# A change to a kernel

A Trainium2 kernel in raw Bass. Each change is traced through the code before it is run; then its result is given, and at the end why.

## The inputs

From the reference program:

~~~python
kernel_name = 'mk_xattn_ffn_d2_seqx_r4_0d88ba'
~~~

The reference program's inputs, by name, type and shape:

~~~text
x: float32 [16, 256, 256]
ctx_1024: float32 [16, 120, 256]
L0_ffn_w_gate: float32 [1024, 256]
L0_ffn_w_up: float32 [1024, 256]
L0_ffn_w_down: float32 [256, 1024]
L1_xattn_Wq1: float32 [256, 512]
L1_xattn_Wk1: float32 [256, 512]
L1_xattn_Wv1: float32 [256, 512]
L1_xattn_Wk2: float32 [256, 512]
L1_xattn_Wv2: float32 [256, 512]
L1_xattn_Wo: float32 [512, 256]
L1_xattn_bo: float32 [256]
L1_ffn_phi_w: float32 [2048, 256]
L1_ffn_phi_b: float32 [2048]
L1_ffn_expert_w: float32 [64, 256, 256]
L1_ffn_expert_b: float32 [64, 256]
~~~

## The kernel

This version passes the check below. Parts that the changes do not touch are left out, as marked.

~~~python
from contextlib import ExitStack
import concourse.bass as bass
from concourse import mybir
ALU = mybir.AluOpType
ACT = mybir.ActivationFunctionType
F32 = mybir.dt.float32
F16 = mybir.dt.float16
BF16 = mybir.dt.bfloat16
AX = mybir.AxisListType
P = 128
B, S, D = 16, 256, 256
T = B * S // P
DC = D // P
I = 120
INNER = 1024
HEADS, DH = 8, 64
HD = HEADS * DH
KEYS = S + I
NE, PS = 64, 32
SLOTS = NE * PS
LN_EPS = 1e-5
BIG = 1e30
ROUND = 12582912.0
BLK = 7
# ... lines 25 to 30 stand in the diff
    def did(self, ins):
        ins.then_inc(self.sem, 1)
        self.n = self.n + 1
    def seen(self):
        self.eng.wait_ge(self.sem, self.n)
    def then(self, ins):
        self.did(ins)
        self.seen()
    def rounds(self, start, i, each):
        self.n = start + i * each
def hold(eng, sem, value):
    eng.wait_ge(sem, value)
    eng.wait_ge(sem, 1)
def moments(own, dve, stats, mv, tmp):
    even, odd, mean, var = stats[:, :, 1], stats[:, :, 4], mv[:, :, 0], mv[:, :, 1]
    own.did(dve.tensor_tensor(mean, even, odd, ALU.add))
    own.did(dve.tensor_tensor(tmp, even, odd, ALU.subtract))
    own.then(dve.tensor_tensor(var, stats[:, :, 2], stats[:, :, 5], ALU.add))
    own.did(dve.tensor_scalar(mean, mean, 0.5, None, ALU.mult))
    own.then(dve.tensor_tensor(tmp, tmp, tmp, ALU.mult))
    own.then(dve.tensor_scalar(tmp, tmp, 0.25, None, ALU.mult))
    own.then(dve.scalar_tensor_tensor(out=var, in0=var, scalar=1.0 / D, in1=tmp, op0=ALU.mult, op1=ALU.add))
def pairs(eng, n, body):
    body(0, 0, 0, False)
    body(1, 1, 0, False)
    with eng.Fori(1, n // 2) as i:
        body(2 * i, 0, i, True)
        body(2 * i + 1, 1, i, True)
def staged(eng, n, *stages, unroll=2):
    deepest = max(lag for lag, _ in stages)
    head = -(-(deepest + unroll) // unroll) * unroll
    def static(j):
        for lag, body in stages:
            b = j - lag
            if 0 <= b < n:
                body(b, b % unroll, b // unroll, b >= unroll)
    for j in range(head):
        static(j)
    with eng.Fori(head // unroll, n // unroll) as i:
        for at in range(unroll):
            for lag, body in stages:
                body(unroll * i + (at - lag), (at - lag) % unroll, i + (at - lag) // unroll, True)
    for j in range(n, n + deepest):
        static(j)
def late(b, least):
    return not isinstance(b, int) or b >= least
def block_width(k):
    return min(BW, S - k * BW)
def program(nc, x, ctx, ctxT, w_gateT, w_upT, w_downT, wq1, wk1, wv1, wk2, wv2, wo, bo, phiT, phi_b,
            expert_w, expert_b, ident_c, lane_start_c, path_end_c, head_sel_c, consts, out, stop):
    cost_d = nc.dram_tensor("cost_d", [B, I, S], F32, kind="Internal").ap()
    path_d = nc.dram_tensor("path_d", [B, I, S], F32, kind="Internal").ap()
    with ExitStack() as top:
        resid = top.enter_context(nc.sbuf_tensor("resid", [P, T, D], F32))
# ... lines 85 to 91 left out
        align(nc, ps, resid, mv, stats, ident, roots, x_in, x, ctx, ctxT, ident_c, lane_start_c, path_end_c, cost_d, path_d)
        if stop != 1:
            ffn(nc, psum, resid, mv, stats, ident, roots, w_gateT, w_upT, w_downT)
        if stop not in (1, 2):
            attention(nc, psum, resid, mv, stats, ident, roots, ctxT, wq1, wk1, wv1, wk2, wv2, wo, bo, head_sel_c)
# ... lines 97 to 105 left out
def shift_lanes(dve, out, src, by):
    inside = [LANES - 1 if n == LANES - 1 else (n + by) % LANES for n in range(LANES)]
    return dve.stream_shuffle(out, src, [base + n for base in range(0, 32, LANES) for n in inside])
def rstd_root(act, roots, nth, var, root):
    var_ready, root_ready = roots
    act.wait_ge(var_ready, nth)
    act.activation(root, var, ACT.Sqrt).then_inc(root_ready, 1)
def rstd_of(own, dve, roots, nth, var, root, rstd, tmp):
    var_ready, root_ready = roots
    dve.tensor_scalar(var, var, LN_EPS, None, ALU.add).then_inc(var_ready, 1)
    dve.wait_ge(var_ready, nth)
    dve.wait_ge(root_ready, nth)
    own.then(dve.reciprocal(rstd, root))
    own.then(dve.tensor_tensor(tmp, rstd, rstd, ALU.mult))
    own.then(dve.tensor_tensor(tmp, tmp, var, ALU.mult))
    own.then(dve.tensor_scalar(tmp, tmp, -0.5, 1.5, ALU.mult, ALU.add))
    own.then(dve.tensor_tensor(rstd, rstd, tmp, ALU.mult))
def align(nc, ps, resid, mv, stats, ident, roots, x_in, x, ctx, ctxT, ident_c, lane_start_c, path_end_c, cost_d, path_d):
    with ExitStack() as c:
        def sb(name, shape, dt=F32):
            return c.enter_context(nc.sbuf_tensor(name, shape, dt))
        def sem(name):
            return c.enter_context(nc.semaphore(name))
        ones = sb("ones", [P, I])
        rstd = sb("rstd", [P, T])
        rtmp = sb("rtmp", [P, T])
        rroot = sb("rroot", [P, T])
# ... lines 133 to 143 stand in the diff
        cost = sb("cost", [P, STEPS, BW])
        acc = sb("acc", [P, STEPS + 1, BW + 1])
        row = sb("row", [P, 2, BW + 1])
        least = sb("least", [P, BW])
        pick = sb("pick", [P, STEPS, 2, BW], BF16)
        left = sb("left", [P, STEPS, BW + 1], BF16)
        tie = sb("tie", [P, STEPS, BW], BF16)
        marks = sb("marks", [P, 2, BW + 1])
        flow = sb("flow", [P, 2, BW + 2])
# ... lines 153 to 160 stand in the diff
            sem("dots_psum"), sem("aa_ready"), sem("d2_ready"), sem("root_ready"), sem("dist_ready"))
        cost_out, cost_in = [sem(f"cost_out{n}") for n in range(2)], sem("cost_in")
# ... lines 163 to 172 stand in the diff
                for q in range(4):
                    sp.dma_start(resid[:, 8 * q:8 * q + 8, :],
                                 x.rearrange("b (h p) d -> p (b h) d", p=P)[:, 8 * q:8 * q + 8, :]).then_inc(x_in, 16)
# ... lines 176 to 188 stand in the diff
                def store(b, par, r, again):
# ... lines 190 to 226 stand in the diff
                    for k in range(DC):
                        pe.matmul(dot_ps[par][0:I, 0:S], ctxTb[:, par, k, :], xnT[:, par, k, :],
                                  start=(k == 0), stop=(k == DC - 1))
                    for k in range(DC):
# ... lines 231 to 246 stand in the diff
                def transposed(b, par, r, again):
# ... lines 248 to 268 stand in the diff
                dve.memset(ones[:], 1.0).then_inc(ones_set, 1)
                dve.wait_ge(x_in, 64)
                for t in range(T):
                    own.did(dve.bn_stats(stats[:, t, :], resid[:, t, :]))
                own.seen()
                moments(own, dve, stats, mv, rtmp[:])
                rstd_of(own, dve, roots, 1, mv[:, :, 1], rroot[:], rstd[:], rtmp[:])
                start = own.n
                def normalise(b, par, r, again):
                    if again:
                        dve.wait_ge(xnT_psum, b - 1)
                    for h in range(2):
# ... lines 281 to 313 stand in the diff
                own.seen()
                dve.sem_inc(row_ready, 1)
                dve.wait_ge(cost_in, 16 * BLK)
                start = own.n
                def forth(s, par, first=False):
                    own.rounds(start, s, 2)
                    old, new = row[:, par], row[:, 1 - par]
                    if not first:
                        dve.wait_ge(row_saved, s)
                    dve.wait_ge(row_ready, s + 1)
                    own.did(dve.tensor_tensor(least[:], old[:, 1:], old[:, 0:BW], ALU.min))
# ... lines 325 to 335 stand in the diff
                dve.wait_ge(row_saved, STEPS + 1)
                own.did(dve.memset(left[:, :, 0:1], 1.0))
                own.then(dve.tensor_tensor(cost[:], above, lft, ALU.min))
                own.did(dve.tensor_tensor(dg_, diag, cost[:], ALU.is_le))
                own.then(dve.tensor_tensor(tie[:], above, lft, ALU.is_le))
                own.then(dve.tensor_tensor(up_, tie[:], dg_, ALU.is_gt))
                own.then(dve.tensor_tensor(lf_, up_, dg_, ALU.is_equal))
                own.did(dve.memset(flow[:], 0.0))
                own.did(dve.memset(marks[:], 0.0))
                own.did(dve.memset(edge[:], 0.0))
                own.seen()
                dve.tensor_tensor_scan(marks[:, 0, ::-1], left[:, STEPS - 1, :], inflow[:, ::-1], edge[:],
                                       ALU.mult, ALU.add).then_inc(mark_ready, 1)
                dve.wait_ge(mark_ready, 1)
                start = own.n
                def back(n, par, s):
                    own.rounds(start, n - 1, 3)
                    old, new = marks[:, 1 - par], marks[:, par]
                    own.did(dve.tensor_tensor(flow[:, :, 1:BW + 1], old[:, 1:].unsqueeze(1).to_broadcast([P, 2, BW]),
                                              pick[:, s + 1, :, :], ALU.mult))
                    own.then(shift_lanes(dve, edge[:], old[:, 0:1], -1))
                    own.then(dve.tensor_tensor(inflow[:], flow[:, 0, 0:BW + 1], flow[:, 1, 1:BW + 2], ALU.add))
                    dve.wait_ge(mark_saved, n)
# ... lines 359 to 369 stand in the diff
                    dve.tensor_tensor(both, both, xt_ps[par], ALU.add).then_inc(resid_ready, 1)
                    hold(dve, resid_ready, b + 1)
                    for h in range(2):
                        dve.bn_stats(stats[:, 2 * b + h, :], resid[:, 2 * b + h, :])
                pairs(dve, B, add)
def ffn(nc, psum, resid, mv, stats, ident, roots, w_gateT, w_upT, w_downT):
    KC = INNER // P
    with ExitStack() as c:
        def sb(name, shape, dt=F32):
            return c.enter_context(nc.sbuf_tensor(name, shape, dt))
        def sem(name):
            return c.enter_context(nc.semaphore(name))
        w_f = [sb(f"w{n}_f", [P, DC * INNER]) for n in range(3)]
        w_t = [sb(f"w{n}_t", [P, DC * INNER]) for n in range(3)]
        w_q = [sb(f"w{n}_q", [P, DC * INNER], BF16) for n in range(3)]
# ... lines 385 to 390 left out
        xn = sb("f_xn", [P, 2, D])
        xr = sb("f_xr", [P, 2, D])
        xq = sb("f_xq", [P, 2, D], BF16)
        xqT = sb("f_xqT", [P, 2, D], BF16)
# ... lines 395 to 417 left out
        down_ps = [psum[:, 6, 0:D], psum[:, 7, 0:D]]
        with nc.Block() as block:
# ... lines 420 to 425 left out
            def _(pool):
                def settle(b, par, r, again):
# ... lines 428 to 430 left out
                    pool.tensor_tensor(hq[:, par, :], hr[:, par, :], magic[:].to_broadcast([P, INNER]),
                                       ALU.subtract).then_inc(hq_ready, 1)
                pool.memset(magic[:], ROUND).then_inc(magic_set, 1)
                pool.wait_ge(magic_set, 1)
                pairs(pool, T, settle)
            @block.tensor
            def _(pe):
# ... lines 438 to 458 left out
                def narrow(b, par, r, again):
# ... lines 460 to 466 left out
                    for k in range(KC):
                        ins = pe.matmul(down_ps[par], hqT[:, par, k * P:(k + 1) * P], w_q[2][:, k * D:(k + 1) * D],
                                        start=(k == 0), stop=(k == KC - 1))
                    ins.then_inc(down_psum, 1)
                staged(pe, T, (0, widen), (1, narrow))
            @block.scalar
            def _(act):
                rstd_root(act, roots, 2, mv[:, :, 1], rroot[:])
                def first(b, par, r, again):
                    act.wait_ge(xq_psum, b + 1)
                    act.activation(xqT[:, par, :], xq_ps[:, 0:D], ACT.Copy).then_inc(xqT_ready, 1)
                    act.wait_ge(wide_psum, b + 1)
                    act.activation(silu[:, par, :], gate_ps, ACT.Silu, scale=ad[:, par, 0:1]).then_inc(silu_ready, 1)
                def second(b, par, r, again):
                    act.wait_ge(hq_psum, b + 1)
                    act.activation(hqT[:, par, :], hq_ps, ACT.Copy).then_inc(hqT_ready, 1)
                staged(act, T, (0, first), (1, second))
            @block.vector
            def _(dve):
                one, two = Steps(dve, a_steps), Steps(dve, b_steps)
                dve.memset(ones[:], 1.0).then_inc(w_ones, 1)
                dve.tensor_copy(identb[:], ident[:]).then_inc(setup, 1)
                for n in range(3):
                    dve.wait_ge(w_in[n], 16)
                    dve.tensor_reduce(wabs[:, n:n + 1], w_f[n][:], AX.X, ALU.add, apply_absolute_value=True).then_inc(setup, 1)
# ... lines 492 to 494 left out
                one.then(dve.tensor_scalar(wmean[:], psum[:, 7, 0:3], 1.0 / (D * INNER), 1e-5, ALU.mult, ALU.max))
                one.then(dve.reciprocal(wscale[:], wmean[:]))
                for n in range(3):
                    one.then(dve.tensor_scalar(w_t[n][:], w_f[n][:], wscale[:, n:n + 1], ROUND, ALU.mult, ALU.add))
                    one.then(dve.tensor_scalar(w_t[n][:], w_t[n][:], ROUND, -1.0, ALU.subtract, ALU.max))
                    dve.tensor_scalar(w_q[n][:], w_t[n][:], 1.0, None, ALU.min).then_inc(w_ready, 1)
                base = one.n
                def quantise(b, par, r, again):
                    one.rounds(base, b, 6)
                    one.then(dve.tensor_scalar(xn[:, par, :], resid[:, b, :], mv[:, b, 0:1], rstd[:, bass.ds(b, 1)],
                                               ALU.subtract, ALU.mult))
                    one.then(dve.tensor_reduce(amax[:, par, :], xn[:, par, :], AX.X, ALU.max, apply_absolute_value=True))
                    one.then(dve.tensor_scalar(amax[:, par, :], amax[:, par, :], 1e-5, 1.0 / 127.0, ALU.max, ALU.mult))
                    one.did(dve.reciprocal(aq[:, par, :], amax[:, par, :]))
# ... lines 509 to 511 left out
                    one.then(dve.tensor_scalar(xr[:, par, :], xn[:, par, :], aq[:, par, :], ROUND, ALU.mult, ALU.add))
                    if again:
                        dve.wait_ge(xq_psum, b - 1)
                    dve.tensor_scalar(xq[:, par, :], xr[:, par, :], ROUND, 127.0, ALU.subtract, ALU.min).then_inc(xq_ready, 1)
                def product(b, par, r, again):
                    two.rounds(0, b, 4)
# ... lines 518 to 523 left out
                    two.did(dve.reciprocal(hs[:, par, :], hmax[:, par, :]))
# ... lines 525 to 527 left out
                    dve.tensor_scalar(hr[:, par, :], h[:, par, :], hs[:, par, :], ROUND, ALU.mult, ALU.add).then_inc(hr_ready, 1)
                def add(b, par, r, again):
                    dve.wait_ge(down_psum, b + 1)
                    dve.scalar_tensor_tensor(out=resid[:, b, :], in0=down_ps[par], scalar=hd[:, par, :], in1=resid[:, b, :],
                                             op0=ALU.mult, op1=ALU.add).then_inc(resid_new, 1)
                    hold(dve, resid_new, b + 1)
                    dve.bn_stats(stats[:, b, :], resid[:, b, :])
                staged(dve, T, (0, quantise), (1, product), (2, add))
def attention(nc, psum, resid, mv, stats, ident, roots, ctxT, wq1, wk1, wv1, wk2, wv2, wo, bo, head_sel_c):
# ... lines 537 to 541 left out
    rows = [P, P, I]
    with ExitStack() as c:
        def sb(name, shape, dt=F32):
            return c.enter_context(nc.sbuf_tensor("t_" + name, shape, dt))
        def sem(name):
            return c.enter_context(nc.semaphore("t_" + name))
        w_f = [sb(f"w_f{n}", [P, DC, HD]) for n in range(5)]
        w_parts = [[sb(f"w_{n}_{part}", [P, DC, HD], F16) for part in "hl"] for n in range(5)]
        wo_sb = sb("wo", [P, HD // P, D])
        bo_sb = sb("bo", [P, 2, D])
# ... lines 552 to 555 left out
        xn = sb("xn", [P, 2, 2, D])
        xTh, xTl = sb("xTh", [P, DC, S], F16), sb("xTl", [P, DC, S], F16)
        ctxTb = sb("ctxTb", [P, 2, DC, I])
# ... lines 559 to 570 left out
        ctx_in = [sem(f"ctx_in{n}") for n in range(2)]
# ... lines 572 to 587 left out
        with nc.Block() as block:
            @block.sync
            def _(sp):
# ... lines 591 to 596 left out
                def load(b, par, r, again):
                    if again:
                        sp.wait_ge(cTl_ready, b - 1)
                    sp.dma_start(ctxTb[:, par], ctxT[b].rearrange("(c p) i -> p c i", p=P)).then_inc(ctx_in[par], 16)
                pairs(sp, B, load)
            @block.gpsimd
            def _(pool):
# ... lines 604 to 608 left out
                for n, (f, (high, low)) in enumerate(zip(w_f, w_parts)):
                    pool.wait_ge(weights_ready, 6 + n)
                    pool.tensor_tensor(low[:], f[:], high[:], ALU.subtract).then_inc(weights_ready, 1)
                def split_context(b, par, r, again):
# ... lines 613 to 615 left out
                    pool.tensor_tensor(cTl[:, par], ctxTb[:, par], cTh[:, par], ALU.subtract).then_inc(cTl_ready, 1)
                    pool.wait_ge(xn_ready, 2 * b + 2)
                    pool.tensor_tensor(resid[:, bass.ds(2 * b, 2), :], resid[:, bass.ds(2 * b, 2), :], bo_sb[:],
                                       ALU.add).then_inc(biased, 1)
                pairs(pool, B, split_context)
            @block.tensor
            def _(pe):
                pe.wait_ge(setup, 3)
                def turn(b, par, r, again):
                    pe.wait_ge(xn_ready, 2 * b + 2)
                    if late(b, 1):
                        pe.wait_ge(bank_free[0], 5 * b)
                    if late(b, 3):
                        pe.wait_ge(added, b - 2)
                    for h in range(2):
                        for k in range(DC):
                            ins = pe.transpose(bank[0][:, k * S + h * P:k * S + (h + 1) * P],
                                               xn[:, par, h, k * P:(k + 1) * P], ident[:])
                    ins.then_inc(xt_psum, 1)
# ... lines 635 to 669 left out
                def turn_output(b, par, r, again):
                    pe.wait_ge(o_ready, PAIRS * (b + 1))
                    for g in range(2):
                        pe.wait_ge(bank_free[g], 5 * (min(b + 3, B) if isinstance(b, int) else b + 3))
# ... lines 674 to 761 left out
            def _(act):
                rstd_root(act, roots, 3, mv[:, :, 1], rroot[:])
                def turned(b, par, r, again):
                    if again:
                        act.wait_ge(v_psum, KT * (b - 1))
                    act.wait_ge(ctx_in[par], 16 * (r + 1))
                    act.activation(cTh[:, par], ctxTb[:, par], ACT.Copy).then_inc(cTh_ready, 1)
                    act.wait_ge(xt_psum, b + 1)
                    act.activation(xTh[:].rearrange("p c s -> p (c s)"), bank[0], ACT.Copy).then_inc(xTh_ready, 1)
                def projected(b, par, r, again):
                    for n in range(2):
                        act.wait_ge(q_psum, 2 * b + n + 1)
                        act.activation(qh[:, par, 2 * n:2 * n + 2, :].rearrange("p m s -> p (m s)"), bank[1 - n],
                                       ACT.Copy, scale=1.0 / WS).then_inc(qh_ready, 1)
                    for m in range(HEADS // 2):
                        act.wait_ge(k_psum, 4 * b + m + 1)
                        act.activation(kh[:, par, m, :], bank[1 - m % 2][:, 0:KEYS], ACT.Copy, scale=1.0 / WS).then_inc(kh_ready, 1)
                    if late(b, 2):
                        act.wait_ge(pv_psum, PAIRS * (b - 1))
                    for j in range(KT):
                        act.wait_ge(v_psum, KT * b + j + 1)
                        act.activation(v[0:rows[j], par, j, :, 0:DH],
                                       bank[1 - j % 2][0:rows[j], :].rearrange("p (h d) -> p h d", d=DH),
                                       ACT.Copy, scale=1.0 / WS).then_inc(bank_free[1 - j % 2], 1)
                def turned_output(b, par, r, again):
                    for n in range(2):
                        act.wait_ge(oT_psum, 2 * b + n + 1)
                        act.activation(oT[:, 2 * n:2 * n + 2, :].rearrange("p m s -> p (m s)"), bank[n], ACT.Copy).then_inc(oT_ready, 1)
# ... lines 790 to 799 left out
                def shifted(b, par, r, again):
                    act.wait_ge(shift_psum, b + 1)
                    act.activation(shiftT[:, par, :], shift_ps, ACT.Copy).then_inc(shiftT_ready, 1)
# ... lines 803 to 805 left out
            def _(dve):
# ... lines 807 to 813 left out
                def normalise(b, par, r, again):
                    if again:
                        dve.wait_ge(xt_psum, b - 1)
                    for h in range(2):
                        dve.tensor_scalar(xn[:, par, h, :], resid[:, 2 * b + h, :], mv[:, 2 * b + h, 0:1],
                                          rstd[:, bass.ds(2 * b + h, 1)], ALU.subtract, ALU.mult).then_inc(xn_ready, 1)
                def less(out, psum_of, high):
                    return dve.scalar_tensor_tensor(out=out, in0=psum_of, scalar=1.0 / WS, in1=high, op0=ALU.mult, op1=ALU.subtract)
                def low_x(b, par, r, again):
                    dve.wait_ge(xTh_ready, b + 1)
                    flat = [x[:].rearrange("p c s -> p (c s)") for x in (xTh, xTl)]
                    dve.tensor_tensor(flat[1], bank[0], flat[0], ALU.subtract).then_inc(xTl_ready, 1)
# ... lines 826 to 840 left out
                def split(b, par, r, again):
# ... lines 842 to 846 left out
                    dve.scalar_tensor_tensor(out=shift[:, par, :, HEADS:], in0=top[:, par], scalar=-1.0,
                                             in1=shift[:, par, :, 0:HEADS], op0=ALU.mult, op1=ALU.subtract).then_inc(shift_ready, 1)
                def normal(p):
                    def body(b, par, r, again):
                        dve.wait_ge(pv_psum, PAIRS * b + p + 1)
                        dve.reciprocal(rsum[:, p % 2, :], pv_ps[:, :, DH]).then_inc(rsum_ready, 1)
# ... lines 853 to 855 left out
                        for u in range(2):
                            ins = dve.tensor_tensor(o[:, par, :, (2 * p + u) * DH:(2 * p + u + 1) * DH],
# ... lines 858 to 861 left out
                def add(b, par, r, again):
# ... lines 863 to 865 left out
                    dve.tensor_tensor(both, both, bank[0], ALU.add).then_inc(added, 1)
# ... lines 867 to 874 left out
def moe(nc, psum, resid, mv, stats, ident, roots, phiT, phi_b, expert_w, expert_b, consts, out):
# ... lines 876 to 884 left out
    with ExitStack() as outer:
        def sb(name, shape, dt=F32):
            return outer.enter_context(nc.sbuf_tensor("m_" + name, shape, dt))
        def sem(name):
            return outer.enter_context(nc.semaphore("m_" + name))
# ... lines 890 to 914 left out
        with nc.Block() as block:
            @block.sync
            def _(sp):
# ... lines 918 to 920 left out
                def store(b, par, r, again):
                    sp.wait_ge(y_added, 2 * b + 2)
                    sp.dma_start(rows[:, bass.ds(GT * b, GT), :], resid[:, bass.ds(GT * b, GT), :]).then_inc(stored, 16)
# ... lines 924 to 926 left out
            def _(pe):
# ... lines 928 to 954 left out
                def sums(b, par, r, again):
# ... lines 956 to 964 left out
            def _(act):
# ... lines 966 to 973 left out
                def high(s):
                    def body(b, par, r, again):
# ... lines 976 to 978 left out
                        act.activation(ch[:, s % 4, :], e[:, par, s, :], ACT.Copy).then_inc(ch_ready, 1)
# ... lines 980 to 985 left out
            def _(pool):
                def low(s):
                    def body(b, par, r, again):
                        pool.wait_ge(ch_ready, ST * b + s + 1)
                        pool.tensor_tensor(cl[:, s % 4, :], e[:, par, s, :], ch[:, s % 4, :], ALU.subtract).then_inc(cl_ready, 1)
# ... lines 991 to 993 left out
            def _(dve):
                dve.wait_ge(c_in, 32)
                dve.tensor_copy(selC[:], selC_f[:]).then_inc(selC_ready, 1)
                def accumulate(s):
                    def body(b, par, r, again):
# ... lines 999 to 1006 left out
                        ins = dve.tensor_tensor(total[:, s % 2, :], before, e[:, par, s, :], ALU.add)
                        ins.then_inc(tot_ready, 2 if s == 1 else 1)
                    return body
                def normalise(s):
                    def body(b, par, r, again):
                        if s == 0:
                            dve.wait_ge(inv_ready, b + 1)
                        dve.tensor_tensor(e[:, par, s, :], e[:, par, s, :], inv[:, par, :], ALU.mult).then_inc(norm_ready, 1)
                    return body
                def invert(b, par, r, again):
                    dve.wait_ge(sum_psum, b + 1)
                    dve.reciprocal(inv[:, par, :], sum_ps).then_inc(inv_ready, 1)
                def add(b, par, r, again):
                    dve.wait_ge(y_step, ST * (b + 1))
                    for t in range(2):
                        both = resid[:, bass.ds(GT * b + 2 * t, 2), :]
                        dve.tensor_tensor(both, both, y_ps[:, par, 2 * t:2 * t + 2, :], ALU.add).then_inc(y_added, 1)
# ... lines 1024 to 1027 left out
def gather_slots(nc, psum, resid, mv, stats, ident, roots, phiT, phi_b, expert_w, expert_b, consts,
                 xTh, xTl, ph, pl, shiftC, phib_col, yh, yl, PHI, Q, QS, QE, ST, EP):
    with ExitStack() as c:
        def sb(name, shape, dt=F32):
            return c.enter_context(nc.sbuf_tensor("g_" + name, shape, dt))
        def sem(name):
            return c.enter_context(nc.semaphore("g_" + name))
        slots_in = sb("slots_in", [P, DC, SLOTS])
        cmax = sb("cmax", [P, T, Q, PS])
        with ExitStack() as c1:
# ... lines 1038 to 1071 left out
            with nc.Block() as block:
# ... lines 1073 to 1082 left out
                def _(pe):
                    def turn(b, par, r, again):
                        pe.wait_ge(xn_ready, b + 1)
                        if again:
                            pe.wait_ge(xTl_ready, b - 1)
                        for k in range(DC):
                            ins = pe.transpose(x_ps[par][:, k * P:(k + 1) * P], xn[:, par, k * P:(k + 1) * P], ident[:])
                        ins.then_inc(x_psum, 1)
# ... lines 1091 to 1095 left out
                    with pe.Fori(0, Q) as q:
# ... lines 1097 to 1112 left out
                        def gather(t, slot, r, again):
                            u = T * q + t
                            pe.wait_ge(dl_ready, u + 1)
                            if not late(t, 1):
                                pe.wait_ge(slot_taken, 2 * q + 1)
                            first, last = isinstance(t, int) and t == 0, isinstance(t, int) and t == T - 1
                            for k in range(DC):
                                high = xh[:, t, k * P:(k + 1) * P]
                                pe.matmul(slot_ps[k], high, dh[:, slot, :], start=first, stop=False, skip_group_check=True)
                                pe.matmul(slot_ps[k], high, dl[:, slot, :], start=False, stop=False, skip_group_check=True)
                                ins = pe.matmul(slot_ps[k], xl[:, t, k * P:(k + 1) * P], dh[:, slot, :], start=False, stop=last,
                                                skip_group_check=True)
                            ins.then_inc(slot_psum, 1)
# ... lines 1126 to 1131 left out
                def _(act):
                    rstd_root(act, roots, 4, mv[:, :, 1], rroot[:])
                    def highs(b, par, r, again):
                        hold(act, xn_ready, b + 1)
                        act.activation(xh[:, b, :], xn[:, par, :], ACT.Copy).then_inc(xh_ready, 1)
                        hold(act, x_psum, b + 1)
                        act.activation(xTh[:, :, bass.ds(b * P, P)], x_ps[par].rearrange("p (c t) -> p c t", c=DC),
                                       ACT.Copy).then_inc(xTh_ready, 1)
                    pairs(act, T, highs)
                    with act.Fori(0, Q) as q:
                        def take_tops(t, slot, r, again):
                            act.wait_ge(spT_psum, T * q + t + 1)
                            act.activation(spT[:, slot % 2, :], spT_ps[0:2 * QE, 0:P], ACT.Copy).then_inc(spT_ready, 1)
# ... lines 1145 to 1150 left out
                        def high(t, slot, r, again):
# ... lines 1152 to 1155 left out
                            act.activation(dh[:, slot, :], e[:, slot, :], ACT.Copy).then_inc(dh_ready, 1)
                        staged(act, T, (0, take_tops), (0, exponential), (1, high), unroll=4)
                @block.gpsimd
                def _(pool):
                    with pool.Fori(0, Q) as q:
# ... lines 1161 to 1167 left out
                        def low(t, slot, r, again):
                            pool.wait_ge(dh_ready, T * q + t + 1)
                            pool.tensor_tensor(dl[:, slot, :], e[:, slot, :], dh[:, slot, :], ALU.subtract).then_inc(dl_ready, 1)
                        staged(pool, T, (0, product), (1, low), unroll=4)
                @block.vector
                def _(dve):
# ... lines 1174 to 1179 left out
                    def parts(b, par, r, again):
# ... lines 1181 to 1184 left out
                        dve.tensor_scalar(xn[:, par, :], resid[:, b, :], mv[:, b, 0:1], rstd[:, bass.ds(b, 1)],
                                          ALU.subtract, ALU.mult).then_inc(xn_ready, 1)
                    def lows(b, par, r, again):
                        dve.wait_ge(xh_ready, b + 1)
                        dve.tensor_tensor(xl[:, b, :], xn[:, par, :], xh[:, b, :], ALU.subtract).then_inc(xl_ready, 1)
                        dve.wait_ge(xTh_ready, b + 1)
                        toks = bass.ds(b * P, P)
                        dve.tensor_tensor(xTl[:, :, toks], x_ps[par].rearrange("p (c t) -> p c t", c=DC), xTh[:, :, toks],
                                          ALU.subtract).then_inc(xTl_ready, 1)
# ... lines 1194 to 1196 left out
                    for k in range(DC):
                        own.then(dve.tensor_scalar(ph[:, k, :], phi_f[:, k, :], PHI, None, ALU.mult))
                        dve.scalar_tensor_tensor(out=pl[:, k, :], in0=phi_f[:, k, :], scalar=PHI, in1=ph[:, k, :],
                                                 op0=ALU.mult, op1=ALU.subtract).then_inc(phi_ready, 1)
# ... lines 1201 to 1207 left out
                    with dve.Fori(0, Q) as q:
                        def tops(t, slot, r, again):
# ... lines 1210 to 1221 left out
                            dve.scalar_tensor_tensor(out=sp_[:, par, QE:], in0=top[:, par, :], scalar=-1.0,
                                                     in1=sp_[:, par, 0:QE], op0=ALU.mult, op1=ALU.subtract).then_inc(sp_ready, 1)
                        def sums(t, slot, r, again):
# ... lines 1225 to 1227 left out
                            dve.tensor_reduce(esum[:, par, :], e[:, slot, :].rearrange("p (n s) -> p n s", s=PS),
                                              AX.X, ALU.add).then_inc(esum_ready, 1)
# ... lines 1230 to 1232 left out
                            dve.reciprocal(einv[:, par, :], esum[:, par, :]).then_inc(einv_ready, 1)
                        staged(dve, T, (0, tops), (1, sums), unroll=4)
                        for k in range(DC):
                            dve.wait_ge(slot_psum, T * (q + 1))
                            dve.tensor_copy(slots_in[:, k, bass.ds(q * QS, QS)], slot_ps[k]).then_inc(slot_taken, 1)
        experts(nc, psum, ident, roots, slots_in, cmax, expert_w, expert_b, consts, shiftC, yh, yl, Q, ST, EP)
def experts(nc, psum, ident, roots, slots_in, cmax, expert_w, expert_b, consts, shiftC, yh, yl, Q, ST, EP):
    RING = 4
    with ExitStack() as c:
        def sb(name, shape, dt=F32):
            return c.enter_context(nc.sbuf_tensor("x_" + name, shape, dt))
        def sem(name):
            return c.enter_context(nc.semaphore("x_" + name))
# ... lines 1246 to 1267 left out
        with nc.Block() as block:
            @block.sync
            def _(sp):
                sp.dma_start(esel[:], consts["esel"]).then_inc(b_in, 16)
                def load(s, slot, r, again):
                    if late(s, RING):
                        sp.wait_ge(y_psum, s - RING + 1)
                    sp.dma_start(bias[:, slot, :], expert_b[bass.ds(EP * s, EP), :]).then_inc(w_in[slot], 16)
# ... lines 1276 to 1279 left out
            def _(pe):
                pe.wait_ge(setup, 1)
                def turn(s, par, r, again):
                    pe.wait_ge(copied, s + 1)
                    if again:
                        pe.wait_ge(clipped, s - 1)
                    for k in range(DC):
                        ins = pe.transpose(bank[par][:, k * P:(k + 1) * P], xT[:, par, k, :], ident[:])
                    ins.then_inc(slot_psum, 1)
# ... lines 1289 to 1317 left out
            def _(act):
                def copy(s, par, r, again):
                    if again:
                        act.wait_ge(slot_psum, s - 1)
                    act.activation(xT[:, par], slots_in[:, :, bass.ds(s * P, P)], ACT.Copy).then_inc(copied, 1)
                pairs(act, ST, copy)
                def take(t, par, r, again):
                    hold(act, cs_psum, t + 1)
                    for n in range(2):
                        act.activation(shiftC[:, bass.ds((2 * t + n) * P, P)],
                                       psum[:, 2 + par, :].bitcast(BF16)[n * 2 * PS:(n + 1) * 2 * PS, 0:P],
                                       ACT.Copy).then_inc(cs_taken, 1)
# ... lines 1330 to 1336 left out
                def turned(s, par, r, again):
# ... lines 1338 to 1340 left out
                    act.activation(thT[:, par, :], bank[4 + par], ACT.Copy).then_inc(thT_ready, 1)
                def take_y(s, par, r, again):
# ... lines 1343 to 1345 left out
                    act.activation(y[:, par, :], bank[6 + par], ACT.Copy).then_inc(y_ready, 1)
                staged(act, ST, (0, tanh), (0, turned), (1, take_y))
            @block.vector
            def _(dve):
# ... lines 1350 to 1353 left out
                dve.scalar_tensor_tensor(out=cs[:, :, PS:], in0=cm[:], scalar=-1.0, in1=cs[:, :, 0:PS],
                                         op0=ALU.mult, op1=ALU.subtract).then_inc(cs_ready, 1)
# ... lines 1356 to 1364 left out
                def normalise(s, par, r, again):
                    if again:
                        dve.wait_ge(th_ready, s - 1)
                    dve.tensor_scalar(a[:, par, :], slots[:, s, :], smv[:, s, 0:1], rstd[:, bass.ds(s, 1)],
                                      ALU.subtract, ALU.mult).then_inc(a_ready, 1)
                def parts(s, par, r, again):
# ... lines 1371 to 1373 left out
                    dve.tensor_tensor(yl[:, s, :], y[:, par, :], yh[:, s, :], ALU.subtract).then_inc(yl_ready, 1)
# ... lines 1375 to 1413 left out
~~~

## The check

Each version is built for the chip and then run in the instruction-level simulator with its race detector on. The run must end, and the outputs must be finite and agree with the reference within bounds. A version can fail by a data race, a semaphore race, a deadlock, NaN or inf, wrong values, a read of memory that it has not written, or a refusal by the build. The simulator fills memory that was never written with NaN and refuses most reads of bytes that still belong to an earlier tile.

## Change 1, to the kernel above

~~~diff
--- before.py
+++ after.py
@@ -25,6 +25,7 @@
 BW = 37
 LANES = 8
 STEPS = I + BLK - 1
+UNROLL = 6
 class Steps:
     def __init__(self, eng, sem):
         self.eng, self.sem, self.n = eng, sem, 0
@@ -133,11 +134,11 @@
         xn = sb("xn", [P, 2, 2, D])
         xnT = sb("xnT", [P, 2, DC, S])
         xsq = sb("xsq", [P, 2, DC, S])
-        ctxb = sb("ctxb", [P, 2, D])
+        ctx_all = sb("ctx_all", [I, B, D])
         ctxTb = sb("ctxTb", [P, 2, DC, I])
-        csq = sb("csq", [P, D])
-        scr = sb("scr", [P, 2, S])
-        aa = sb("aa", [P, 2])
+        csq = sb("csq", [I, D])
+        scr = sb("scr", [P, 3, S])
+        aa = sb("aa", [I, B])
         d2 = sb("d2", [P, 2, S])
         root = sb("root", [P, 2, S])
         dist = sb("dist", [P, 2, S])
@@ -153,8 +154,10 @@
         inflow = sb("inflow", [P, BW + 1])
         edge = sb("edge", [P, 1])
         path = sb("path", [P, STEPS, BW])
-        maskb = sb("maskb", [P, 2, S])
-        consts_in, ctx_in, start_in = sem("consts_in"), [sem(f"ctx_in{n}") for n in range(2)], sem("start_in")
+        masks = sb("masks", [I, B, S])
+        QB = B // 4
+        consts_in, start_in, ctx_in = sem("consts_in"), sem("start_in"), sem("ctx_in")
+        ctxT_in = [sem(f"ctxT_in{n}") for n in range(2)]
         ones_set, cost_set = sem("ones_set"), sem("cost_set")
         xn_ready, xnT_psum, xnT_ready = sem("xn_ready"), sem("xnT_psum"), sem("xnT_ready")
         dots_psum, aa_ready, d2_ready, root_ready, dist_ready = (
@@ -163,10 +166,24 @@
         row_ready, row_saved, mark_ready, mark_saved = (
             sem("row_ready"), sem("row_saved"), sem("mark_ready"), sem("mark_saved"))
         path_out, mask_in, gathered, resid_ready = (
-            sem("path_out"), [sem(f"mask_in{n}") for n in range(2)], sem("gathered"), sem("resid_ready"))
-        dve_steps = sem("dve_steps")
+            sem("path_out"), [sem(f"mask_in{n}") for n in range(4)], sem("gathered"), sem("resid_ready"))
+        dve_steps, sum_steps, newton_steps = sem("dve_steps"), sem("sum_steps"), sem("newton_steps")
         xt_ps = [ps[0], ps[1]]
         dot_ps = [ps[2], ps[3]]
+        def skewed_costs(eng, half):
+            eng.wait_ge(cost_set, 1)
+            for par in range(2):
+                eng.wait_ge(cost_out[par], 16 * B // 2)
+            for k in range(half, BLK, 2):
+                w = block_width(k)
+                eng.dma_start(cost[BLK - 1 - k:P:LANES, k:k + I, 0:w],
+                              cost_d[:, :, k * BW:k * BW + w]).then_inc(cost_in, 16)
+        def store_paths(eng, half):
+            eng.wait_ge(mark_saved, STEPS)
+            for k in range(half, BLK, 2):
+                w = block_width(k)
+                eng.dma_start(path_d[:, :, k * BW:k * BW + w],
+                              path[BLK - 1 - k:P:LANES, k:k + I, 0:w]).then_inc(path_out, 16)
         with nc.Block() as block:
             @block.sync
             def _(sp):
@@ -176,13 +193,18 @@
                 sp.dma_start(ident[:], ident_c).then_inc(consts_in, 16)
                 sp.dma_start(row[:, 0, 0:1], lane_start_c).then_inc(start_in, 16)
                 sp.dma_start(inflow[:], path_end_c).then_inc(start_in, 16)
+                sp.dma_start(ctx_all[:], ctx.rearrange("b i d -> i b d")).then_inc(ctx_in, 16)
                 def load(b, par, r, again):
                     if again:
                         sp.wait_ge(dots_psum, b - 1)
-                        sp.wait_ge(aa_ready, b - 1)
-                    sp.dma_start(ctxb[0:I, par, :], ctx[b]).then_inc(ctx_in[par], 16)
-                    sp.dma_start(ctxTb[:, par], ctxT[b].rearrange("(c p) i -> p c i", p=P)).then_inc(ctx_in[par], 16)
+                    sp.dma_start(ctxTb[:, par], ctxT[b].rearrange("(c p) i -> p c i", p=P)).then_inc(ctxT_in[par], 16)
                 pairs(sp, B, load)
+                skewed_costs(sp, 0)
+                store_paths(sp, 0)
+                sp.wait_ge(path_out, 16 * BLK)
+                for n in range(4):
+                    sp.dma_start(masks[:, QB * n:QB * (n + 1), :],
+                                 path_d[QB * n:QB * (n + 1)].rearrange("b i s -> i b s")).then_inc(mask_in[n], 16)
             @block.gpsimd
             def _(pool):
                 pool.memset(cost[:], BIG).then_inc(cost_set, 1)
@@ -190,37 +212,19 @@
                     pool.wait_ge(dist_ready, b + 1)
                     pool.dma_start(cost_d[b], dist[0:I, par, :]).then_inc(cost_out[par], 16)
                 pairs(pool, B, store)
-                pool.wait_ge(cost_set, 1)
-                for par in range(2):
-                    pool.wait_ge(cost_out[par], 16 * B // 2)
-                for k in range(BLK):
-                    w = block_width(k)
-                    pool.dma_start(cost[BLK - 1 - k:P:LANES, k:k + I, 0:w],
-                                   cost_d[:, :, k * BW:k * BW + w]).then_inc(cost_in, 16)
-                pool.wait_ge(mark_saved, STEPS)
-                for k in range(BLK):
-                    w = block_width(k)
-                    pool.dma_start(path_d[:, :, k * BW:k * BW + w],
-                                   path[BLK - 1 - k:P:LANES, k:k + I, 0:w]).then_inc(path_out, 16)
-                pool.wait_ge(path_out, 16 * BLK)
-                def masks(b, par, r, again):
-                    if again:
-                        pool.wait_ge(gathered, b - 1)
-                    pool.dma_start(maskb[0:I, par, :], path_d[b]).then_inc(mask_in[par], 16)
-                    pool.dma_start(ctxb[0:I, par, :], ctx[b]).then_inc(mask_in[par], 16)
-                pairs(pool, B, masks)
             @block.tensor
             def _(pe):
                 pe.wait_ge(consts_in, 16)
                 pe.wait_ge(ones_set, 1)
-                def products(b, par, r, again):
+                def turn(b, par, r, again):
                     pe.wait_ge(xn_ready, 2 * b + 2)
                     for h in range(2):
                         for k in range(DC):
                             ins = pe.transpose(xt_ps[par][:, k * S + h * P:k * S + (h + 1) * P],
                                                xn[:, par, h, k * P:(k + 1) * P], ident[:])
                     ins.then_inc(xnT_psum, 1)
-                    pe.wait_ge(ctx_in[par], (r + 1) * 32)
+                def products(b, par, r, again):
+                    pe.wait_ge(ctxT_in[par], (r + 1) * 16)
                     pe.wait_ge(xnT_ready, (b + 1) * 2)
                     if again:
                         pe.wait_ge(d2_ready, b - 1)
@@ -231,16 +235,16 @@
                         ins = pe.matmul(dot_ps[par][0:I, S:2 * S], ones[:], xsq[:, par, k, :],
                                         start=(k == 0), stop=(k == DC - 1))
                     ins.then_inc(dots_psum, 1)
-                pairs(pe, B, products)
-                def gather(b, par, r, again):
-                    pe.wait_ge(mask_in[par], (r + 1) * 32)
-                    if again:
+                staged(pe, B, (0, turn), (1, products))
+                for b in range(B):
+                    if b % QB == 0:
+                        pe.wait_ge(mask_in[b // QB], 16)
+                    if b >= 2:
                         pe.wait_ge(resid_ready, b - 1)
                     for h in range(2):
-                        ins = pe.matmul(xt_ps[par][:, h * D:(h + 1) * D], maskb[0:I, par, h * P:(h + 1) * P],
-                                        ctxb[0:I, par, :], start=True, stop=True)
+                        ins = pe.matmul(xt_ps[b % 2][:, h * D:(h + 1) * D], masks[:, b, h * P:(h + 1) * P],
+                                        ctx_all[:, b, :], start=True, stop=True)
                     ins.then_inc(gathered, 1)
-                pairs(pe, B, gather)
             @block.scalar
             def _(act):
                 rstd_root(act, roots, 1, mv[:, :, 1], rroot[:])
@@ -248,21 +252,24 @@
                     act.wait_ge(xnT_psum, b + 1)
                     act.activation(xnT[:, par].rearrange("p c s -> p (c s)"), xt_ps[par], ACT.Copy).then_inc(xnT_ready, 1)
                     act.activation(xsq[:, par].rearrange("p c s -> p (c s)"), xt_ps[par], ACT.Square).then_inc(xnT_ready, 1)
+                def square_root(b, par, r, again):
+                    if again:
+                        act.wait_ge(dist_ready, b - 1)
                     act.wait_ge(d2_ready, b + 1)
                     act.activation(root[0:I, par, :], d2[0:I, par, :], ACT.Sqrt).then_inc(root_ready, 1)
-                pairs(act, B, transposed)
+                staged(act, B, (0, transposed), (1, square_root))
+                skewed_costs(act, 1)
                 act.wait_ge(row_ready, 1)
                 act.activation(acc[:, 0, :], row[:, 0, :], ACT.Copy).then_inc(row_saved, 1)
-                with act.Fori(0, STEPS // 2) as i:
-                    for par in range(2):
-                        act.wait_ge(row_ready, 2 * i + par + 2)
-                        act.activation(acc[:, 2 * i + par + 1, :], row[:, 1 - par, :], ACT.Copy).then_inc(row_saved, 1)
-                def save_marks(n, par):
-                    act.wait_ge(mark_ready, n + 1)
-                    act.activation(path[:, STEPS - 1 - n, :], marks[:, par, 1:], ACT.Copy).then_inc(mark_saved, 1)
-                with act.Fori(0, STEPS // 2) as i:
-                    save_marks(2 * i, 0)
-                    save_marks(2 * i + 1, 1)
+                with act.Fori(0, STEPS // UNROLL) as i:
+                    for n in range(UNROLL):
+                        act.wait_ge(row_ready, UNROLL * i + n + 2)
+                        act.activation(acc[:, UNROLL * i + n + 1, :], row[:, 1 - n % 2, :], ACT.Copy).then_inc(row_saved, 1)
+                with act.Fori(0, STEPS // UNROLL) as i:
+                    for n in range(UNROLL):
+                        act.wait_ge(mark_ready, UNROLL * i + n + 1)
+                        act.activation(path[:, STEPS - 1 - n - UNROLL * i, :], marks[:, n % 2, 1:], ACT.Copy).then_inc(mark_saved, 1)
+                store_paths(act, 1)
             @block.vector
             def _(dve):
                 own = Steps(dve, dve_steps)
@@ -281,33 +288,37 @@
                         t = 2 * b + h
                         dve.tensor_scalar(xn[:, par, h, :], resid[:, t, :], mv[:, t, 0:1], rstd[:, bass.ds(t, 1)],
                                           ALU.subtract, ALU.mult).then_inc(xn_ready, 1)
+                sums, newton = Steps(dve, sum_steps), Steps(dve, newton_steps)
+                dve.wait_ge(ctx_in, 16)
+                for b in range(B):
+                    if b:
+                        dve.wait_ge(aa_ready, b)
+                    dve.tensor_tensor_reduce(csq[:], ctx_all[:, b, :], ctx_all[:, b, :], 1.0, 0.0,
+                                             ALU.mult, ALU.add, aa[:, b:b + 1]).then_inc(aa_ready, 1)
+                dve.wait_ge(aa_ready, B)
+                def squares(b, par, rnd, again):
+                    sums.rounds(0, b, 2)
+                    dve.wait_ge(dots_psum, b + 1)
+                    s = scr[0:I, 0, :]
+                    sums.then(dve.tensor_scalar(s, dot_ps[par][0:I, S:2 * S], aa[:, bass.ds(b, 1)], None, ALU.add))
+                    sums.then(dve.scalar_tensor_tensor(out=s, in0=dot_ps[par][0:I, 0:S], scalar=-2.0, in1=s,
+                                                       op0=ALU.mult, op1=ALU.add))
+                    dve.tensor_scalar(d2[0:I, par, :], s, 0.0, None, ALU.max).then_inc(d2_ready, 1)
                 def distances(b, par, rnd, again):
-                    own.rounds(start, b, 7)
-                    dve.wait_ge(ctx_in[par], (rnd + 1) * 32)
-                    dve.tensor_tensor_reduce(csq[0:I, :], ctxb[0:I, par, :], ctxb[0:I, par, :], 1.0, 0.0,
-                                             ALU.mult, ALU.add, aa[0:I, par:par + 1]).then_inc(aa_ready, 1)
-                    dve.wait_ge(aa_ready, b + 1)
-                    dve.wait_ge(dots_psum, b + 1)
-                    d, r, s, y = (d2[0:I, par, :], root[0:I, par, :], scr[0:I, 0, :], scr[0:I, 1, :])
-                    own.then(dve.tensor_scalar(s, dot_ps[par][0:I, S:2 * S], aa[0:I, par:par + 1], None, ALU.add))
-                    own.then(dve.scalar_tensor_tensor(out=s, in0=dot_ps[par][0:I, 0:S], scalar=-2.0, in1=s,
-                                                      op0=ALU.mult, op1=ALU.add))
-                    dve.tensor_scalar(d, s, 0.0, None, ALU.max).then_inc(d2_ready, 1)
+                    newton.rounds(0, b, 5)
+                    d, r, s, y = (d2[0:I, par, :], root[0:I, par, :], scr[0:I, 1, :], scr[0:I, 2, :])
                     dve.wait_ge(d2_ready, b + 1)
                     dve.wait_ge(root_ready, b + 1)
-                    own.then(dve.tensor_tensor(s, r, r, ALU.mult))
-                    own.did(dve.tensor_tensor(s, d, s, ALU.subtract))
-                    own.then(dve.tensor_scalar(y, r, 1e-18, 2.0, ALU.max, ALU.mult))
-                    own.then(dve.reciprocal(y, y))
-                    own.then(dve.tensor_tensor(s, s, y, ALU.mult))
+                    newton.did(dve.tensor_tensor(s, r, r, ALU.mult))
+                    newton.then(dve.tensor_scalar(y, r, 1e-18, 2.0, ALU.max, ALU.mult))
+                    newton.did(dve.tensor_tensor(s, d, s, ALU.subtract))
+                    newton.then(dve.reciprocal(y, y))
+                    newton.then(dve.tensor_tensor(s, s, y, ALU.mult))
                     if again:
                         dve.wait_ge(cost_out[par], 16 * rnd)
                     dve.tensor_tensor(dist[0:I, par, :], r, s, ALU.add).then_inc(dist_ready, 1)
-                def batch(b, par, r, again):
-                    normalise(b, par, r, again)
-                    distances(b, par, r, again)
-                pairs(dve, B, batch)
-                own.rounds(start, B, 7)
+                staged(dve, B, (0, normalise), (1, squares), (2, distances))
+                own.n = start
                 own.did(dve.memset(row[:, 0, 1:], BIG))
                 own.did(dve.memset(row[:, 1, :], BIG))
                 dve.wait_ge(start_in, 32)
@@ -325,11 +336,11 @@
                     own.then(shift_lanes(dve, new[:, 0:1], old[:, BW:BW + 1], 1))
                     dve.tensor_tensor_scan(new[:, 1:], least[:], cost[:, s, :], new[:, 0:1],
                                            ALU.min, ALU.add).then_inc(row_ready, 1)
-                forth(0, 0, True)
-                forth(1, 1)
-                with dve.Fori(1, STEPS // 2) as i:
-                    forth(2 * i, 0)
-                    forth(2 * i + 1, 1)
+                for s in range(UNROLL):
+                    forth(s, s % 2, s == 0)
+                with dve.Fori(1, STEPS // UNROLL) as i:
+                    for s in range(UNROLL):
+                        forth(UNROLL * i + s, s % 2)
                 own.rounds(start, STEPS, 2)
                 above, diag, lft = acc[:, 0:STEPS, 1:], acc[:, 0:STEPS, 0:BW], acc[:, 1:, 0:BW]
                 up_, dg_, lf_ = pick[:, :, 0, :], pick[:, :, 1, :], left[:, :, BW:0:-1]
@@ -359,11 +370,12 @@
                     dve.tensor_tensor_scan(new[:, ::-1], left[:, s, :], inflow[:, ::-1], edge[:],
                                            ALU.mult, ALU.add).then_inc(mark_ready, 1)
                     dve.wait_ge(mark_ready, n + 1)
-                back(1, 1, STEPS - 2)
-                with dve.Fori(1, STEPS // 2) as i:
-                    s = dve.snap(STEPS - 1 - 2 * i)
-                    back(2 * i, 0, s)
-                    back(2 * i + 1, 1, s - 1)
+                for n in range(1, UNROLL):
+                    back(n, n % 2, STEPS - 1 - n)
+                with dve.Fori(1, STEPS // UNROLL) as i:
+                    s = dve.snap(STEPS - 1 - UNROLL * i)
+                    for n in range(UNROLL):
+                        back(UNROLL * i + n, n % 2, s - n)
                 def add(b, par, r, again):
                     dve.wait_ge(gathered, b + 1)
                     both = resid[:, bass.ds(2 * b, 2), :].rearrange("p h d -> p (h d)")
~~~

### Trace

**Step 1. The diff in order.**
- `UNROLL = 6` is new.
- Buffers: `ctx_all [I,B,D]` replaces `ctxb`, `masks [I,B,S]` replaces `maskb`, `csq` and `aa` are resized, and `scr` has 3 rows.
- Semaphores: `ctx_in` becomes single, `ctxT_in[2]`, `mask_in[4]`, `sum_steps` and `newton_steps`.
- The `cost` reloads and `path_d` stores are split between SP (k = 0,2,4,6) and ACT (k = 1,3,5). The mask loads move to SP in quarters.
- PE: `turn` and `products` are staged with lags 0 and 1, and the gather is static over b.
- ACT: `transposed` and `square_root` are staged, and the path loops are unrolled by 6.
- DVE: row sums come first, then `normalise`, `squares`, `distances` with lags 0, 1, 2. `forth` and `back` are unrolled by 6.

**Step 2. Space.** `ctx_all` and `masks` take 16384 bytes each. Adding resid 32768, xn+xnT+xsq 12288, ctxTb 1920, csq+scr+aa 4160, d2+root+dist 6144, cost 18648, acc 19304, pick 18648, left 9576, tie 9324, path 18648 and small items of about 4 KB gives roughly 188 KB. The Trainium skill, on the SBUF page, leaves about 208 KiB (212992 bytes), so some 25 KB remain. The left-out names in `program` are not counted, but that gap is wide.

**Step 3. Trip counts of `staged`.** On DVE deepest=2 and unroll=2, so head=4: static j=0..3, loop i=2..7 (j=4..15), static j=16,17. The smallest looped b is 2, where again=True is right. PE and ACT have head=4 and tail j=16. For lag 1 at `at`=0, par=(-1)%2=1 and r=i-1. At j=4 that gives b=3, r=1, which is correct.

**Step 4. PSUM banks `xt_ps`.** Can `turn(b)` overwrite ps[b%2] while ACT reads b-2? PE order is turn(b-1), products(b-2), turn(b). `products(b-2)` waits `xnT_ready, (b+1) * 2` at its own b, which is 2(b-1), so both activations of b-2 have finished. For b=2, products(0) waits for 2. Closed.

**Step 5. `xnT` and `xsq`.** `transposed(b)` overwrites the pair read by products(b-2). ACT runs square_root(b-2) first, waiting d2_ready ≥ b-1, and that squares waited dots_psum ≥ b-1. For b=2: d2_ready ≥ 1, dots_psum ≥ 1. The order is explicit.

**Step 6. `dot_ps` and `ctxTb`.** products(b) waits d2_ready ≥ b-1, and squares(b-2) read the bank before its d2 increment, with `sums.then` waits between. load(b) waits dots_psum ≥ b-1, and products uses `ctxT_in[par], (r + 1) * 16` with one DMA per slot in flight. No partial count can pass.

**Step 7. `d2`, `root`, `dist`.** squares(b) writes d2[par] after distances(b-2), which waited root_ready ≥ b-1 (ACT's read ended) and whose own read of d was seen by `newton.then`. square_root(b) waits dist_ready ≥ b-1 before overwriting root. dist waits cost_out[par] ≥ 16*rnd: b=4 needs 32, the stores of b=0 and 2. All are covered.

**Step 8. Step counts.** `squares` makes 2 counted instructions and `rounds(0, b, 2)` matches. `distances` has did, then, did, then, then = 5, matching `rounds(0, b, 5)`. In it, s=r*r and y are both seen at count 2; s=d-s and the reciprocal are both seen at count 4. Every read of a fresh value has its wait. `own` is idle meanwhile, so `own.n = start` is the true count.

**Step 9. Is reuse of `scr` ordered on DVE?** Row 0: squares(0) ends by reading it at j=1, and squares(1) writes it at j=2. Between them stands normalise(2), whose xn_ready 6 lets turn(2) run, then products(1) gives dots_psum 2, for which squares(1) waits. Later trips have `newton.then` waits on younger instructions. Row 1: dist(b-1) reads s and distances(b) writes it. In steady state squares' waits stand between.

**Step 10. The tail j=17.** At j=16 distances(14) ends with the read of scr row 1, and j=17 begins directly with distances(15). Its waits, d2_ready 16 and root_ready 16, follow from squares(15) and square_root(15). The latter waits only dist_ready 14, which dist(13) makes true. So nothing but queue order puts dist(14)'s read before the write `s = r*r`. The Trainium skill calls the VectorE queue strict FIFO and measures staleness for a same-engine read after write. Here the older instruction reads and the younger writes the same row in the same order at the same 1x rate, so values are safe. Whether the detector demands a wait for such a pair is not shown; this stays as the residual risk.

**Step 11. Deadlock in the pipeline.** DVE j: normalise(j) needs turn(j-2). squares(j-1) needs products(j-1), which follows turn(j) (xn_ready given) and transposed(j-1). That needs square_root(j-3) with d2_ready j-2 and dist_ready j-4, both earlier. distances(j-2) needs square_root(j-2) with dist_ready j-3, given at DVE j-2. No cycle.

**Step 12. Row sums.** `ctx_in` 16 is one whole DMA. csq is rewritten only after `aa_ready, b`, and `aa_ready, B` precedes use. `aa[:, bass.ds(b, 1)]` is [120,1] at partition 0, matching `dot_ps[par][0:I]`. Legal scalar.

**Step 13. Split DMAs.** Both halves wait cost_set and both cost_out at 128. SP has 4 and ACT 3, so cost_in reaches 112 = 16*BLK, the complete total. path_out likewise reaches 112, before SP reads `path_d`. ACT's store waits mark_saved 126 after its own activations. The DMAs are uncast fp32 on SP/ACT, with about 1920 short rows each, far under the descriptor limit.

**Step 14. Unrolled recurrences.** 126/6=21. `forth`: static s=0..5, then 6i+s up to 125, and parity is preserved since 6 is even. ACT waits row_ready 6i+n+2 ≤ 127 and writes acc up to 126. `back`: static n=1..5, then n up to 125 with s=125-6i-n, last 0. `pick[:, s+1]` stays in 1..125. ACT path rows run 125..0 and marks[n%2] matches par.

**Step 15. Gather.** mask_in[b//4] ≥ 16 precedes each quarter, and each quarter has its own semaphore. lhsT is [120,128], rhs [120,256], output [128,256]. For b≥2 resid_ready ≥ b-1 frees the bank. `ctx_all` reaches PE without its own wait, but DVE's ctx_in wait precedes mark_ready, mark_saved, path_out and mask_in, so the chain orders it. b=0,1 reuse ps banks whose ACT reads products(14) and products(15) had awaited.

**Step 16. Weighing.** Counts, shapes, banks and chains agree. The riskiest new access is scr row 1 between distances(14) and distances(15), closed only by VectorE's in-order queue. The PSUM reuse by `turn` is closed by `pe.wait_ge(xnT_ready, (b + 1) * 2)`. The forecast is a pass, with a data race report as the alternative.

Verdict before the run: it passes the check (chance of passing: 77 in 100).

### Result

The version failed with a data race.

~~~text
RaceCondition: Single-core race (core 0)
WRITE(scr) without proper synchronization with prior op READ(scr) which is DVE instruction #248, but this WRITE is only synchronized with DVE instructions through #247.
Prior Instruction I-846 : DVE TensorTensor wait:S[cost_out0]>=112 out=[dt.float32@dist_set:[[512, 120], [1, 256]]] in=[dt.float32@root_set:[[512, 120], [1, 256]], dt.float32@scr_set+256:[[768, 120], [1, 256]]] op=AluOpType.add  update:S[dist_ready]++1
Current Instruction I-849 : DVE TensorTensor wait:S[root_ready]>=16 out=[dt.float32@scr_set+256:[[768, 120], [1, 256]]] in=[dt.float32@root_set+256:[[512, 120], [1, 256]], dt.float32@root_set+256:[[512, 120], [1, 256]]] op=AluOpType.mult  update:S[newton_steps]++1
~~~

## Trying a fix

Step 10 found this. I-846 is `distances(14)` reading `scr` row 1 into `dist`, DVE #248; I-849 is `distances(15)` writing that row, synchronized only through #247. Missing is a `dist_ready` wait of b before `s` is rewritten; row 0 and `y` have such waits already.

~~~diff
--- before.py
+++ after.py
@@ -307,4 +307,6 @@
                 def distances(b, par, rnd, again):
                     newton.rounds(0, b, 5)
+                    if late(b, 1):
+                        dve.wait_ge(dist_ready, b)
                     d, r, s, y = (d2[0:I, par, :], root[0:I, par, :], scr[0:I, 1, :], scr[0:I, 2, :])
                     dve.wait_ge(d2_ready, b + 1)
~~~

For b = 15 the new wait needs `dist_ready` at 15, which the last instruction of `distances(14)` raises, so its read of row 1 has ended. Each awaited increment stands earlier on the same queue and rests on no later one, so no deadlock arises. No step count or buffer changes. The remaining risk is a second fault behind this one, in the unrolled recurrences, the split DMAs or the static gather; their counts and chains hold on recount. Chance of passing: 88 in 100.

The patched version passed the check.

The run confirms that this message is gone and that none followed; it does not show the order on a chip, where the patched version was not run. The patch cures the fault: `dve.wait_ge(dist_ready, b)` adds a real order for b = 15, while on earlier trips the waits of `squares` already gave it. It gives up the chance for the last `s = r * r` to start before the previous add ends.

## Why change 1 failed

The message supplies the rule: a write after a read on VectorE needs a wait or an explicit drain that covers the read, and queue order does not count as one. The passing kernel reused `s` in the same way, but there `dve.wait_ge(aa_ready, b + 1)` waited on a reduce younger than the previous add. On a chip (not run) harm looks unlikely with an in-order VectorE queue, but the staleness measured there is of a read after a write, which does not settle this pair.

The trace in hindsight. Step 10 reached the exact pair and correctly found that "nothing but queue order" separates it. It then called the values safe from strict FIFO and equal rates and left the detector's demand as a residual risk. That argument concerned values, while the check also fails a version for a race.

Strict FIFO gives issue order. By the VectorE page of the Trainium skill, an instruction that is not held can start before the earlier ones have finished, so queue order does not show that the earlier one has finished when the later one starts. The printed code already showed the gap: in the failing version `dist_ready` is awaited on ACT and Pool and nowhere on DVE, and the last counted step before the final add is the `newton.then` multiply. Step 12 closed the rewrite of `csq` on the same engine by its `aa_ready` wait, and the same standard applied to `scr` would have turned step 10 into the finding.

Step 16 repeats the error with "closed only by VectorE's in-order queue".

To carry over. When a loop body is split into lagged stages, check the tail trips where the shallower stages drop out: for each scratch row reused on one VectorE queue, name the semaphore wait that covers the previous trip's last reader, since queue order alone is reported as a race.
